# A change to a kernel

A Trainium2 kernel in raw Bass. Each change is traced through the code before it is run; then its result is given, and at the end why.

## The inputs

The reference program's inputs, by name, type and shape:

~~~text
x: float32 [4, 512, 256]
ctx_2048: float32 [4, 1024, 512]
mask_S_fk1: float32 [512]
mask_S_fk0: float32 [512]
L0_xattn_Wq: float32 [256, 1024]
L0_xattn_Wk: float32 [512, 1024]
L0_xattn_Wv: float32 [512, 1024]
L0_xattn_Wo: float32 [1024, 256]
L0_xattn_bo: float32 [256]
L0_xattn_token_indices_A: int32 [2]
L0_xattn_token_indices_B: int32 [2]
L1_xattn_wq: float32 [256, 256]
L1_xattn_wk: float32 [512, 64]
L1_xattn_wv: float32 [512, 64]
L1_xattn_wo: float32 [256, 256]
L1_xattn_norm_w: float32 [256]
L2_xattn_Wq: float32 [256, 1024]
L2_xattn_Wk: float32 [512, 1024]
L2_xattn_Wv: float32 [512, 1024]
L2_xattn_Wo: float32 [1024, 256]
L2_xattn_bo: float32 [256]
L2_xattn_token_indices_A: int32 [2]
L2_xattn_token_indices_B: int32 [2]
L3_xattn_Wq: float32 [256, 1024]
L3_xattn_Wk: float32 [512, 1024]
L3_xattn_Wv: float32 [512, 1024]
L3_xattn_Wo: float32 [1024, 256]
L3_xattn_bo: float32 [256]
L3_xattn_token_indices_A: int32 [2]
L3_xattn_token_indices_B: int32 [2]
~~~

## The kernel

This version passes the check below. Parts that the changes do not touch are left out, as marked.

~~~python
from contextlib import ExitStack
import concourse.bass as bass
from concourse import mybir
ALU = mybir.AluOpType
ACT = mybir.ActivationFunctionType
F32 = mybir.dt.float32
F16 = mybir.dt.float16
I32 = mybir.dt.int32
AX_X = mybir.AxisListType.X
P = 128
B, TQ, C = 4, 512, 256
TK, CT = 1024, 512
CQ, CK, KT, QT = C // P, CT // P, TK // P, TQ // P
LAYERS, PAIRS, HD, GD = 4, 8, 64, 16
STARTS = (0, PAIRS * B, (PAIRS + 4) * B, (2 * PAIRS + 4) * B)
N = (3 * PAIRS + 4) * B
GROUPED = 1
G0, G1 = STARTS[1], STARTS[2]
# ... lines 19 to 21 left out
HALF = 512
RING = 6
STAGES = 4
SUPPRESS = 20.0
EPS = 1e-5
WS = 64.0
VS = 16.0
QS = HD ** -0.5 / WS
GQS = GD ** -0.5 / WS
WQ0, WK0, WV0 = 0, CQ * P, (CQ + CK) * P
GK0 = 2 * CQ * P
WCOLS = WV0 + CK * P
# ... lines 34 to 40 stand in the diff
def grouped(p):
    return G0 <= p < G1
def set_of(p):
    return p // B
def layer_of_set(w):
# ... lines 46 to 48 left out
def wides(p):
    return min(p, G0) + max(p - G1, 0)
def groups(p):
    return min(max(p - G0, 0), G1 - G0)
def units(p):
    return KT * wides(p) + 2 * KT * groups(p)
def queries(p):
    return wides(p) + 2 * groups(p)
def values_before(p):
    return 2 * wides(p) + 2 * min(groups(p), B)
# ... lines 59 to 66 left out
def owner(n):
    p = max(q for q in range(n // KT + 1) if units(q) <= n)
    return p, n - units(p)
# ... lines 70 to 77 left out
def block_bias(s, i):
    first = STARTS[3] - 2
# ... lines 80 to 82 left out
def early(p):
    return p < N and not any(grouped(q) for q in (p - 2, p - 1, p)) and p >= 1
def passes(s):
    places = [[] for _ in range(8)]
    p = s + 1
    if 0 <= p < N:
        for i, u in enumerate(range(1 if early(p) else 0, 8)):
            places[i].append((p, u))
    if early(s + 2):
        places[7].append((s + 2, 0))
    return places
def turned(s):
    return 0 <= s < N - 1 and not grouped(s) and not G0 - 3 <= s < G0
# ... lines 96 to 101 stand in the diff
            if (p, u) in units_there:
                return s, i, units_there.index((p, u))
def opens(p, u):
    s, i, n = place_of(p, u)
    return turned(s) and i % 2 == 0
def closes(p, u):
    s, i, n = place_of(p, u)
    return turned(s) and i % 2 == 1
def split_sums(p):
    return not grouped(p) and not G0 - 3 <= p < G0
def splits(p):
    return wides(p) - min(max(p - (G0 - 3), 0), 3)
def added(kt):
    return max(kt, 1)
def bank_users():
    users = []
    def then(kind, p, bank=None):
        users.append((kind, p, (1 - users[-1][2] if users else 0) if bank is None else bank))
    for s in range(-2, N):
        now, nxt, far, past = 0 <= s < N, 0 <= s + 1 < N, 0 <= s + 2 < N, 0 <= s - 1 < N
# ... lines 122 to 127 left out
        if turned(s):
            def opening(i, bank):
                for p, u in passes(s)[2 * i]:
                    then("mx", units(p) + u, bank)
# ... lines 132 to 135 left out
            if past:
                then("sum" if grouped(s - 1) else "pvb", s - 1, a)
            opening(1, 1 - a)
            if past:
                then("rb" if grouped(s - 1) else "sum", s - 1, a)
            if far:
                then("q0", s + 2, 1 - a)
                if a:
                    then("k0", s + 2, 1)
                then("k1", s + 2, 0)
            if nxt:
                then("v0", s + 1, 1)
            opening(2, 0)
# ... lines 149 to 160 stand in the diff
                then("bias", 2)
                then("bias", 3)
            if rms_batch(s) is not None:
                then("ms", rms_batch(s), 0)
                then("pvb", s - 1, 1)
                then("k0", s + 2, 1)
            else:
                if past:
                    then("sum" if grouped(s - 1) else "pvb", s - 1)
                if s == -1:
                    then("v0", s + 1)
                elif far:
# ... lines 173 to 254 left out
def reaches(eng, sem, value):
    if value > 0:
        eng.wait_ge(sem, value)
def build(nc, a, out):
    with ExitStack() as ctx:
        def sb(name, shape, dt):
            return ctx.enter_context(nc.sbuf_tensor(name, shape, dt))
        def sem(name):
            return ctx.enter_context(nc.semaphore(name))
# ... lines 264 to 281 left out
        v32 = sb("v32", [P, 2, KT, P], F32)
        pt = sb("pt", [P, RING, 2 * TQ], F32)
# ... lines 284 to 286 left out
        o_h = sb("o_h", [P, TQ], F16)
        o_l = sb("o_l", [P, TQ], F16)
        nmx = sb("nmx", [P, 2, QT, 2], F32)
        nm_w = sb("nm_w", [P, QT, 2, HD], F16)
        nmg = sb("nmg", [P, 2, QT, GH], F32)
        q_part = sb("q_part", [P, TQ], F16)
# ... lines 293 to 295 left out
        sq = sb("sq", [P, CQ, TQ], F32)
        v_rms = sb("v_rms", [P, TQ], F32)
        y_rms = sb("y_rms", [P, TQ], F32)
        iota = sb("iota_sb", [P, TK], F16)
        ident = sb("ident_sb", [P, P], F16)
# ... lines 301 to 307 stand in the diff
        stage = [place.rearrange("p a n -> p (a n)").rearrange("p (c k) -> p c k", c=CK)
                 for place in (pt[:, 0:2, :], pt[:, 2:4, :], pt[:, 4:6, :], acc[:])]
        tok_i = y_rms[:, 0:12].bitcast(I32).rearrange("p (w t) -> p w t", w=3)
        tok_w = v_rms[:, 0:12].rearrange("p (w t) -> p w t", w=3)
# ... lines 312 to 318 left out
        own_t = y_rms[:].bitcast(F16)
        other_t = v_rms[:].bitcast(F16)
        halves = sq[:].rearrange("p c t -> p (c t)").bitcast(F16)
        acc_h, acc_l = halves[:, 0:2 * TQ], halves[:, 2 * TQ:4 * TQ]
        ps_st = ctx.enter_context(nc.psum_tensor("ps_st", [P, 2, 2, TQ], F32))
        ps_sm = ctx.enter_context(nc.psum_tensor("ps_sm", [P, 2, HALF], F32))
# ... lines 325 to 328 left out
        s_ctx_in = [sem(f"s_ctx_in{i}") for i in range(STAGES)]
        s_ctx_h = sem("s_ctx_h")
        s_ctx_l = [sem(f"s_ctx_l{b}") for b in range(B)]
# ... lines 332 to 354 left out
        s_v = sem("s_v")
        s_v_sb = sem("s_v_sb")
# ... lines 357 to 363 left out
        s_exp = sem("s_exp")
        s_acc = sem("s_acc")
        s_pva = sem("s_pva")
        s_pva_sb = sem("s_pva_sb")
        s_pvb = sem("s_pvb")
# ... lines 369 to 389 left out
        s_pv = sem("s_pv")
        s_g_o = sem("s_g_o")
        s_ones = sem("s_ones")
        s_wv_in = sem("s_wv_in")
        s_wv_h = sem("s_wv_h")
# ... lines 395 to 400 stand in the diff
        s_end_sum = sem("s_end_sum")
        s_end_rinv = sem("s_end_rinv")
        s_end_o = sem("s_end_o")
        s_end_o_h = sem("s_end_o_h")
        s_end_o_l0 = sem("s_end_o_l0")
        s_end_o_l1 = sem("s_end_o_l1")
        end_pv, end_sum = ps_sm[:, 0], ps_sm[:, 1]
        end_out = ps_st[:, 0]
        order = bank_users()
        place = {(kind, p): bank for kind, p, bank in order}
        def bank(kind, p):
            return ps_j[:, place[kind, p], :]
        def values_of(p):
            b = batch_of(p)
# ... lines 415 to 420 stand in the diff
        def bias_in(n):
            return bank("bias", n) if n < 16 else ps_sm[:, 1]
        def heads_in(p, u):
            if not grouped(p) and p != G1 and opens(p, u):
                return ps_sm[:, 0], bank("mx", units(p) + u)
            if not grouped(p) and p != G1 and closes(p, u):
                return ps_sm[:, 1], ps_sm[:, 0]
            src = maxima_in(p, u)
            return src[:, 0], src[:, 1]
# ... lines 430 to 441 left out
        def _(sp):
            def load_ctx(n):
                b, half = n // 2, n % 2
                if n >= STAGES:
                    sp.wait_ge(s_ctx_l[(n - STAGES) // 2], n % 2 + 1)
                sp.dma_start(stage[n % STAGES], a["ctx_t"].rearrange("b (c p) k -> b p c k", p=P)
                             [b, :, :, half * HALF:(half + 1) * HALF]).then_inc(s_ctx_in[n % STAGES], 16)
            def load_w(w, first=0, last=3):
                layer, q = layer_of_set(w), w - STARTS[layer_of_set(w)] // B
                reaches(sp, s_w_l, w)
                if layer == GROUPED:
                    parts = ((WQ0, "wq", CQ, 2 * P),) + (((GK0, "wk", CK, P),) if q == 0 else ())
                else:
                    parts = ((WK0, "wk", CK, P), (WQ0, "wq", CQ, P), (WV0, "wv", CK, P))
# ... lines 456 to 464 left out
            def build_keys(p):
                g, b = groups(p) // B, batch_of(p)
                sp.wait_ge(s_k_l, values_before(G0 + b) + 2)
# ... lines 468 to 492 left out
            for dst, name in ((ident[:], "ident"), (bo[:], "bo"), (sel[:], "sel"), (unit[:], "unit")):
                sp.dma_start(dst, a[name]).then_inc(s_const, 16)
# ... lines 495 to 519 left out
            for b in range(B - 1):
                sp.wait_ge(s_x, 2 * (N - B + b) + 2)
                sp.dma_start(of_batch(x_out, b), of_batch(x32, b)).then_inc(s_done, 16)
            for c in range(CQ):
                sp.wait_ge(s_x, 2 * (N - 1) + c + 1)
# ... lines 525 to 527 left out
        def _(pool):
            G = nc.gpsimd
            def split_x_hi(layer, b):
# ... lines 531 to 536 left out
                G.tensor_scalar(of_batch(xh, b), of_batch(x32, b), 1.0, None, ALU.mult).then_inc(s_xs_h, 1)
            def split_x_lo(layer, b):
                pool.wait_ge(s_xs_h, B * WIDE.index(layer) + b + 1)
                G.tensor_tensor(of_batch(xl, b), of_batch(x32, b), of_batch(xh, b), ALU.subtract).then_inc(s_xs, 1)
# ... lines 541 to 549 left out
            def context_lo(n):
                pool.wait_ge(s_ctx_h, n + 1)
                keys = slice(n % 2 * HALF, (n % 2 + 1) * HALF)
                G.tensor_tensor(ctx_l[:, n // 2, :, keys], stage[n % STAGES], ctx_h[:, n // 2, :, keys],
                                ALU.subtract).then_inc(s_ctx_l[n // 2], 1)
            def normed_lo(b):
                pool.wait_ge(s_xn_h, b + 1)
                pool.wait_ge(s_q, queries(G0 - B + b + 1))
                G.tensor_tensor(of_batch(xl, b), sq[:], of_batch(xh, b), ALU.subtract).then_inc(s_xs, 1)
            def add(p, kt):
                n = units(p) + kt
                total = acc[:, p % 2, :]
                pool.wait_ge(s_exp, n + 1)
                if kt == 1:
                    if p == 1:
                        pool.wait_ge(s_ctx_l[3], 2)
# ... lines 566 to 576 stand in the diff
            def column_of_ones(p, half):
                pool.wait_ge(s_v_sb, values_before(p) + 1 + half)
                v = values_of(p)[:, half * 4:half * 4 + 4, :].rearrange("p k (g c) -> p k g c", c=GV)
                G.memset(v[:, :, :, GD:GD + 1], 1.0).then_inc(s_ones, 1)
            def normalize(p):
                if grouped(p):
                    pool.wait_ge(s_sum_sb, p + 1)
                else:
                    pool.wait_ge(s_rinv, 2 * wides(p) + 2)
                if grouped(p):
                    pool.wait_ge(s_g_o, groups(p) + 1)
                else:
                    pool.wait_ge(s_o_un, wides(p) + 1)
                o = o_un[:, p % 2, :]
                G.tensor_tensor(o, o, rinv[:], ALU.mult).then_inc(s_o, 1)
            def output_lo(p):
                pool.wait_ge(s_o_h, p + 1)
                reaches(pool, s_out, 2 * p)
                G.tensor_tensor(o_l[:], o_un[:, p % 2, :], o_h[:], ALU.subtract).then_inc(s_o_l, 1)
            def last_slot():
                q = N - 2
                sums_lo(q)
                for kt in range(1, 4):
                    n, total = units(N - 1) + kt, acc[:, (N - 1) % 2, :]
                    pool.wait_ge(s_exp, n + 1)
                    if kt == 1:
                        pool.wait_ge(s_sum, N - 2)
                        first = pt[:, (n - 1) % RING, :]
                    else:
                        pool.wait_ge(s_end_add_g, kt - 1)
                        first = total
                    G.tensor_tensor(total, first, pt[:, n % RING, :], ALU.add).then_inc(s_end_add_g, 1)
                normalize(q)
                output_lo(q)
                first = slice(0, TQ // 2)
# ... lines 612 to 614 left out
            for s in range(-2, N - 1):
                now, far, past = 0 <= s < N, 0 <= s + 2 < N, 0 <= s - 1
# ... lines 617 to 625 left out
                splitting = s >= 0 and far and layer_of(s + 2) != GROUPED and s + 2 - STARTS[layer_of(s + 2)] < B
# ... lines 627 to 632 left out
                if summing:
                    add(s, 1)
                    add(s, 2)
                if turned(s):
                    add(s, 3)
                if s == G0 + 1:
                    normed_lo(rms_batch(s))
# ... lines 640 to 645 stand in the diff
                    add(s, 4)
                if rms_batch(s) is not None and s <= G0:
                    normed_lo(rms_batch(s))
                if summing:
                    add(s, 5)
                    if s - STARTS[layer_of(s)] < B:
                        add_bo(layer_of(s), batch_of(s))
                    add(s, 6)
                    add(s, 7)
# ... lines 655 to 659 left out
        def _(pe):
            MM = nc.tensor.matmul
            filled = [0]
            def take(kind, p):
# ... lines 664 to 667 left out
                if earlier:
                    before, m, _ = earlier[-1]
                    if before == "pvb":
                        pe.wait_ge(s_o_un, wides(m) + 1)
                    elif before == "pv":
                        pe.wait_ge(s_g_o, groups(m) + 1)
                    elif before == "sum" and grouped(m):
                        pe.wait_ge(s_r_q, groups(m) + 1)
                    elif before in ("sum", "rb"):
                        pe.wait_ge(s_sum_sb, m + 1)
                    elif before == "ms" and m < 2:
                        pe.wait_ge(s_xn, m + 1)
                    elif before == "ms":
# ... lines 681 to 686 stand in the diff
                        pe.wait_ge(s_pva_sb, wides(m) + 1)
                    elif before in ("out0", "out1"):
                        pe.wait_ge(s_x, 2 * m + 1 + int(before[3]))
                    elif before in ("nm0", "nm1"):
                        if grouped(m):
                            pe.wait_ge(s_tile, 2 * groups(m) + 1 + int(before[2]))
                        else:
                            pe.wait_ge(s_ext_q, wides(m) + 1)
                    elif before == "bias":
                        pe.wait_ge(s_bias_sb, m + 1)
                    elif before == "mx":
                        pe.wait_ge(s_max, m + 1)
                    else:
                        pe.wait_ge(s_q_l, queries(m) + 1 + int(before[1]))
# ... lines 701 to 707 left out
            def project_k(p, half, part=None):
                b, r, w = batch_of(p), set_of(p) % 2, GK0 if grouped(p) else WK0
                keys = slice(half * HALF, (half + 1) * HALF)
                if part != 1:
                    pe.wait_ge(s_w_l, set_of(p) + 1)
                    pe.wait_ge(s_ctx_l[b], half + 1)
# ... lines 714 to 721 left out
            def project_q(p, tile):
# ... lines 723 to 725 left out
                dst = take(f"q{tile}", p)
# ... lines 727 to 729 left out
            def project_v(p, half, tiles=range(4)):
# ... lines 731 to 738 left out
                dst = bank(f"v{half}", p)
# ... lines 740 to 744 left out
                if 3 in tiles:
                    last.then_inc(s_v, 1)
            def project_out(p, c):
                pe.wait_ge(s_o_l, p + 1)
                pe.wait_ge(s_wo_l, set_of(p) + 1)
                dst = take(f"out{c}", p)
                cc = slice(c * P, (c + 1) * P)
                products(dst, [(wo_h[:, cc], wo_l[:, cc], o_h[:], o_l[:])]).then_inc(s_out, 1)
            def maxima(p, u):
# ... lines 754 to 758 left out
                else:
                    t, half = piece(u)
                    tile = 0
                    pe.wait_ge(s_k_h, values_before(p) + 1 + half)
                    pe.wait_ge(s_q_h, queries(p) + 1)
                if p == G0 and KT <= u < KT + 2:
                    pe.wait_ge(s_exp, units(G0))
                elif p == G1 + 1 and u == 0:
                    pe.wait_ge(s_exp, units(G1))
# ... lines 768 to 776 left out
                dst = heads_in(p, u)
                for h in range(2):
                    d = slice(h * HD, (h + 1) * HD)
                    if h and halved and closes(p, u) and place_of(p, u)[2] == 0:
                        pe.wait_ge(s_max_a, KT * wides(p) + u)
# ... lines 782 to 784 left out
            def rows_of_maxima(p, tile):
                pe.wait_ge(s_nm16, p + 1)
                dst = take(f"nm{tile}", p)
# ... lines 788 to 792 left out
            def scores(p, i):
                r, layer = p % 3, layer_of(p)
                reaches(pe, s_exp, units(p) + 2 * i)
                if i == 0:
# ... lines 797 to 799 left out
                    pe.wait_ge(s_k_l, values_before(p) + 2)
# ... lines 801 to 807 left out
                pe.wait_ge(s_ext_q, wides(p) + 1)
# ... lines 809 to 816 left out
            def extra_scores(p, i):
                reaches(pe, s_exp, units(p) + 2 * i)
                if i == 0:
                    if p == G1:
                        pe.wait_ge(s_max, units(p + 1))
                    pe.wait_ge(s_ext_q, wides(p) + 1)
# ... lines 823 to 828 left out
            def turned_scores(p, i):
                r = p % 3
                if i == 0:
                    pe.wait_ge(s_q_l, queries(p) + 1)
                    pe.wait_ge(s_k_l, values_before(p) + 2)
# ... lines 834 to 841 left out
            def group_scores(p, j):
# ... lines 843 to 845 left out
                else:
                    pe.wait_ge(s_exp, units(p) + j)
                if j < 2:
                    pe.wait_ge(s_tile, 2 * groups(p) + 1 + tile)
# ... lines 850 to 854 left out
            def group_attend(p, kt):
                pe.wait_ge(s_exp, units(p) + 2 * kt + 2)
# ... lines 857 to 859 left out
                g = groups(p) // B
                for h in range(GH):
                    rows = slice(h * GV, (h + 1) * GV)
                    last = MM(bank("pv", p)[rows, :], values_of(p)[:, kt, g * GV:(g + 1) * GV],
                              pt[:, (units(p) + 2 * kt + h // 2) % RING, h % 2 * TQ:(h % 2 + 1) * TQ],
                              start=kt == 0, stop=kt == KT - 1)
                last.then_inc(s_pv, 1)
            def attend(p, part):
                pe.wait_ge(s_exp, units(p) + 4 * part + 4)
                pe.wait_ge(s_v_sb, values_before(p) + 1 + part)
# ... lines 870 to 875 stand in the diff
                last.then_inc(s_pvb if part else s_pva, 1)
            def sums(p):
                if grouped(p):
                    pe.wait_ge(s_g_o, groups(p) + 1)
                    dst = take("sum", p)
                    for t in range(QT):
                        last = MM(dst[:, t * GH:(t + 1) * GH], o_un[:, p % 2, t * P:(t + 1) * P], sel[:], start=True,
# ... lines 883 to 885 left out
                if split_sums(p):
                    pe.wait_ge(s_acc_l, splits(p) + 1)
                    dst = take("sum", p)
# ... lines 889 to 894 left out
                pe.wait_ge(s_acc, ADDS * (wides(p) + 1))
                dst = take("sum", p)
# ... lines 897 to 900 left out
            def rows_of_reciprocals(p):
                pe.wait_ge(s_r_x, groups(p) + 1)
                dst = take("rb", p)
# ... lines 904 to 906 left out
            def mean_squares(b):
                pe.wait_ge(s_sq, b + 1)
                dst = take("ms", b)
# ... lines 910 to 920 left out
            def wide_slot(s):
                now, nxt, far, past = 0 <= s < N, 0 <= s + 1 < N, 0 <= s + 2 < N, 0 <= s - 1 < N
# ... lines 923 to 986 left out
            def turned_slot(s):
                nxt, far, past = s + 1 < N, s + 2 < N, 0 <= s - 1
                places = iter(passes(s))
                def score_block(i):
                    extra_scores(s, i)
                    opening, n = next(places), block_bias(s, i)
# ... lines 993 to 1015 left out
                if far:
                    project_q(s + 2, 0)
                    if not splits_x(s):
                        project_k(s + 2, 0)
                    project_k(s + 2, 1)
                if nxt:
                    project_v(s + 1, 0)
                score_block(2)
# ... lines 1024 to 1036 stand in the diff
                maxima(s, 9)
                attend(s - 1, 1)
                maxima(s, 10)
                maxima(s, 11)
                project_k(s + 2, 0, 0)
# ... lines 1042 to 1049 left out
            def group_slot(s):
                first, last = s == G0, s == G1 - 1
# ... lines 1052 to 1121 left out
            def last_attend(*tiles):
                p = N - 1
                for kt in tiles:
                    pe.wait_ge(s_exp, units(p) + kt + 1)
                    pe.wait_ge(s_v_sb, values_before(p) + 1 + kt // 4)
# ... lines 1127 to 1129 left out
                    last.then_inc(s_end_pv, 1)
            def last_sums():
                pe.wait_ge(s_end_add_g, 3)
# ... lines 1133 to 1139 left out
            def last_slot():
# ... lines 1141 to 1147 left out
                pe.wait_ge(s_max, units(N))
# ... lines 1149 to 1176 left out
        def _(act):
            A = nc.scalar.activation
# ... lines 1179 to 1183 left out
            def context_hi(n):
                act.wait_ge(s_ctx_in[n % STAGES], 16 * (1 + n // STAGES))
                keys = slice(n % 2 * HALF, (n % 2 + 1) * HALF)
                A(ctx_h[:, n // 2, :, keys], stage[n % STAGES], ACT.Copy).then_inc(s_ctx_h, 1)
            def weights_hi(w):
                r = w % 2
                act.wait_ge(s_w_in, 16 * loads_before(w + 1))
                if w >= 2:
                    act.wait_ge(s_v, values_before(B * (w - 1)))
                    act.wait_ge(s_k, values_before(B * (w - 1)))
                    act.wait_ge(s_q, queries(B * (w - 1)))
                    if w == G1 // B + 1:
                        act.wait_ge(s_kb, 16 * builds_before(G1))
# ... lines 1197 to 1204 left out
                else:
                    A(w_h[:, r], w_raw[:], ACT.Copy, scale=WS).then_inc(s_w_h, 1)
            def group_values_hi():
                act.wait_ge(s_wv_in, 16)
                A(wv_h, wv_raw, ACT.Copy, scale=WS).then_inc(s_wv_h, 1)
            def wo_hi(w):
                act.wait_ge(s_wo_in, 16 * (w + 1))
                reaches(act, s_out, 2 * B * w)
                A(wo_h[:], wo_raw[:], ACT.Copy, scale=WS).then_inc(s_wo_h, 1)
            def keys_hi(p, half):
                r, keys = p % 3, slice(half * HALF, (half + 1) * HALF)
                act.wait_ge(s_k, values_before(p) + 1 + half)
                reaches(act, s_st, units(p - 2))
                if grouped(p):
                    A(k_h[:, r, keys], bank(f"k{half}", p), ACT.Copy, scale=flags[:, FLAG_GK:FLAG_GK + 1]
                      ).then_inc(s_k_h, 1)
                else:
                    A(k_h[:, r, keys], bank(f"k{half}", p), ACT.Copy, scale=1 / WS).then_inc(s_k_h, 1)
            def queries_hi(p, tile=0):
                act.wait_ge(s_q, queries(p) + 1 + tile)
                if grouped(p):
                    act.wait_ge(s_q_l, queries(p) + tile)
                    A(q_part[:], bank(f"q{tile}", p), ACT.Copy, scale=flags[:, FLAG_GQ:FLAG_GQ + 1]).then_inc(s_q_h, 1)
                else:
                    reaches(act, s_st, units(p - 2))
                    A(q_h[:, p % 3, :], bank("q0", p), ACT.Copy, scale=QS).then_inc(s_q_h, 1)
            def values(p, half):
                act.wait_ge(s_v, values_before(p) + 1 + half)
                if grouped(p) and batch_of(p) >= 2:
                    act.wait_ge(s_sum, p - 3)
                elif grouped(p):
                    act.wait_ge(s_pvb if half else s_pva, wides(p - 2) + 1)
                elif G1 <= p < G1 + 2:
# ... lines 1238 to 1262 stand in the diff
                if p == G1:
                    act.wait_ge(s_xs, 2 * B)
                A(acc_h, acc[:, p % 2, :], ACT.Copy).then_inc(s_acc_h, 1)
            def sums_out(p):
                if grouped(p):
                    act.wait_ge(s_rb, groups(p) + 1)
                    A(rinv[:], bank("rb", p), ACT.Copy).then_inc(s_sum_sb, 1)
                    return
                act.wait_ge(s_sum, p + 1)
                reaches(act, s_o, p)
                A(rinv[:], bank("sum", p), ACT.Copy).then_inc(s_sum_sb, 1)
            def reciprocals_out(p):
                act.wait_ge(s_r_q, groups(p) + 1)
# ... lines 1276 to 1278 left out
            def first_half_out(p):
                act.wait_ge(s_pva, wides(p) + 1)
                reaches(act, s_o_l, p - 1)
                A(o_un[:, p % 2, :], bank("pva", p), ACT.Copy).then_inc(s_pva_sb, 1)
            def group_out(p):
                act.wait_ge(s_pv, KT * (groups(p) + 1))
                reaches(act, s_o_l, p - 1)
                A(o_un[:, p % 2, :], bank("pv", p), ACT.Copy).then_inc(s_g_o, 1)
            def columns_of_maxima(p):
                reaches(act, s_nm, queries(p))
                if grouped(p):
                    act.wait_ge(s_comb, groups(p) + 1)
                    act.wait_ge(s_st, units(G0))
                    A(nmg_w.rearrange("p t h n -> p (t h) n"),
                      nmg_min.unsqueeze(2).broadcast_to([P, QT * GH, HD]), ACT.Copy).then_inc(s_nm16, 1)
                else:
                    act.wait_ge(s_max, units(p) + KT)
# ... lines 1296 to 1298 left out
            def output_hi(p):
                act.wait_ge(s_o, p + 1)
                reaches(act, s_out, 2 * p)
                A(o_h[:], o_un[:, p % 2, :], ACT.Copy).then_inc(s_o_h, 1)
            def squares(b):
# ... lines 1304 to 1306 left out
                A(sq[:], of_batch(x32, b), ACT.Square, scale=C ** -0.5).then_inc(s_sq, 1)
            def root_mean_squares(b):
                act.wait_ge(s_ms, b + 1)
                reaches(act, s_xn, b)
                if b >= 2:
                    A(v_rms[:], bank("ms", b), ACT.Copy).then_inc(s_ms_sb, 1)
                    act.wait_ge(s_ms_sb, b - 1)
                link(A(y_rms[:], means_of(b), ACT.Ln, bias=flags[:, FLAG_EPS:FLAG_EPS + 1]))
                A(y_rms[:], y_rms[:], ACT.Exp, scale=-0.5).then_inc(s_rsqrt, 1)
            def normed_hi(b):
                act.wait_ge(s_xn, b + 1)
                act.wait_ge(s_q, queries(G0 - B + b + 1))
                A(of_batch(xh, b), sq[:], ACT.Copy).then_inc(s_xn_h, 1)
            def bias_out(n):
                w, (t, half) = n // 8, piece(n % 8)
                act.wait_ge(s_bias, n + 1)
                if WIDE[w] == 2:
                    act.wait_ge(s_v, values_before(G0 + B))
                elif WIDE[w] == 3:
                    act.wait_ge(s_max, units(STARTS[3] - 1) + n % 8 + 1)
                A(bias_m[:, t, half * HALF:(half + 1) * HALF], bias_in(n), ACT.Copy).then_inc(s_bias_sb, 1)
            for dst, name in ((tok_i, "tokens"), (mask_t, "masks"), (flags[:], "flags"), (iota[:], "iota"),
                              (norm_w[:], "norm_w")):
                act.dma_start(dst, a[name]).then_inc(s_early, 16)
            def split_x_hi(b):
                act.wait_ge(s_x_in[b], 16)
                A(of_batch(xh, b), of_batch(x32, b), ACT.Copy).then_inc(s_xs_h, 1)
# ... lines 1334 to 1337 left out
            def wide_slot(s):
                now, nxt, far, past = 0 <= s < N, 0 <= s + 1 < N, 0 <= s + 2 < N, 0 <= s - 1 < N
# ... lines 1340 to 1342 left out
                def bias(*parts):
# ... lines 1344 to 1404 left out
                if nxt and has_values(s + 1):
# ... lines 1406 to 1411 left out
                if s == -2:
                    act.wait_ge(s_early, 16 * N_EARLY)
                    act.wait_ge(s_init, 1)
                    bias(0, 1)
                if now and s % B == 0:
# ... lines 1417 to 1422 stand in the diff
                def exponentials_of(i):
                    if i < 3:
                        block_bias_out(i)
                    exponentials(s, 2 * i)
# ... lines 1427 to 1432 stand in the diff
                if far and splits_x(s):
                    keys_hi(s + 2, 0)
                if grouped(s - 1):
                    reciprocals_out(s - 1)
                exponentials_of(1)
                if past:
# ... lines 1439 to 1449 stand in the diff
                if s % B == 0 and set_of(s) + 1 < N // B:
                    weights_hi(set_of(s) + 1)
                first_half_out(s)
                block_bias_out(3)
# ... lines 1454 to 1459 stand in the diff
                    wo_hi(set_of(s))
            def group_slot(s):
                first, last = s == G0, s == G1 - 1
                if first:
                    keys_hi(s + 2, 0)
# ... lines 1465 to 1467 left out
                for i in range(20 if last else 16):
                    if first:
# ... lines 1470 to 1531 left out
            def last_slot():
# ... lines 1533 to 1544 left out
                for half in range(2):
                    cols = slice(half * (TQ // 2), (half + 1) * (TQ // 2))
                    act.wait_ge(s_end_o, half + 1)
                    A(o_h[:, cols], o_un[:, p % 2, cols], ACT.Copy).then_inc(s_end_o_h, 1)
# ... lines 1549 to 1557 left out
        def _(dve):
            V = nc.vector
# ... lines 1560 to 1564 left out
            def split_lo(dst, src, scale, hi):
                return V.scalar_tensor_tensor(dst, src, scale, hi, ALU.mult, ALU.subtract)
            def flag(i):
                return flags[:, i:i + 1]
            def context_lo(n):
                dve.wait_ge(s_ctx_h, n + 1)
                keys = slice(n % 2 * HALF, (n % 2 + 1) * HALF)
                V.tensor_tensor(ctx_l[:, n // 2, :, keys], stage[n % STAGES], ctx_h[:, n // 2, :, keys],
                                ALU.subtract).then_inc(s_ctx_l[n // 2], 1)
            def weights_lo(w):
# ... lines 1575 to 1584 left out
                else:
                    split_lo(w_l[:, r], w_raw[:], WS, w_h[:, r]).then_inc(s_w_l, 1)
            def group_values_lo():
                dve.wait_ge(s_wv_h, 1)
                split_lo(wv_l, wv_raw, WS, wv_h).then_inc(s_wv_l, 1)
            def wo_lo(w):
                dve.wait_ge(s_wo_h, w + 1)
                split_lo(wo_l[:], wo_raw[:], WS, wo_h[:]).then_inc(s_wo_l, 1)
# ... lines 1593 to 1618 left out
            def keys_lo(p, half):
                r, keys = p % 3, slice(half * HALF, (half + 1) * HALF)
                dve.wait_ge(s_k_h, values_before(p) + 1 + half)
                if G1 <= p < G1 + 3:
                    dve.wait_ge(s_kb, 16 * builds_before(G1))
                to = all_keys(batch_of(p), half) if grouped(p) else k_l[:, r, keys]
                split_lo(to, bank(f"k{half}", p), 1 / WS, k_h[:, r, keys]).then_inc(s_k_l, 1)
            def queries_lo(p, tile=0):
                dve.wait_ge(s_q_h, queries(p) + 1 + tile)
                if grouped(p):
                    dve.wait_ge(s_st, units(p - 2))
                    split_lo(queries_in(p, tile), bank(f"q{tile}", p), GQS, q_part[:]).then_inc(s_q_l, 1)
                else:
                    split_lo(q_l[:, p % 3, :], bank("q0", p), QS, q_h[:, p % 3, :]).then_inc(s_q_l, 1)
# ... lines 1633 to 1653 left out
            def both_halves(p):
                dve.wait_ge(s_max, units(p + 1))
                dve.wait_ge(s_nm16, p)
                V.tensor_reduce(nmg_min, nmg[:].rearrange("p a t h -> p (t h) a"), AX_X, ALU.min
                                ).then_inc(s_comb, 1)
            def group_rows(p, tile):
                dve.wait_ge(s_nm, queries(p) + 1 + tile)
                q = queries_in(p, tile)
                V.scalar_tensor_tensor(q, bank(f"nm{tile}", p), flag(FLAG_GM), q, ALU.mult, ALU.add).then_inc(s_tile, 1)
            def extra_rows(p):
                dve.wait_ge(s_nm, queries(p) + 1)
# ... lines 1665 to 1670 stand in the diff
                o = o_un[:, p % 2, :]
                V.tensor_tensor(o, bank("pvb", p), o, ALU.add).then_inc(s_o_un, 1)
            def reciprocal_by_query(p):
                dve.wait_ge(s_sum, p + 1)
                V.reciprocal(r_q[:], bank("sum", p)[:, 0:QT * GH]).then_inc(s_r_q, 1)
            def reciprocal(p, part):
                dve.wait_ge(s_sum_sb, p + 1)
                r = rinv[:, part * 256:(part + 1) * 256]
                V.reciprocal(r, r).then_inc(s_rinv, 1)
            def add_out(p, c):
                dve.wait_ge(s_out, 2 * p + c + 1)
                reaches(dve, s_x, 2 * (p - B) + c + 1)
                if layer_of(p) in WIDE and p - STARTS[layer_of(p)] < B:
                    dve.wait_ge(s_x_bo, B * WIDE.index(layer_of(p)) + batch_of(p) + 1)
                xs = x32[:, c, batch_of(p) * TQ:(batch_of(p) + 1) * TQ]
                V.scalar_tensor_tensor(xs, bank(f"out{c}", p), 1 / (WS * VS), xs, ALU.mult, ALU.add).then_inc(s_x, 1)
# ... lines 1687 to 1712 left out
            V.tensor_tensor(bias_q[:], mask_t, sq[:, 1, :], ALU.subtract).then_inc(s_init, 1)
            def wide_slot(s):
                now, nxt, far, past = 0 <= s < N, 0 <= s + 1 < N, 0 <= s + 2 < N, 0 <= s - 1 < N
# ... lines 1716 to 1741 left out
                if s < 0:
                    if s == -1:
                        dve.wait_ge(s_ctx_l[1], 1)
# ... lines 1745 to 1760 left out
                if past:
                    add_out(s - 1, 1)
                peak()
                if nxt and not grouped(s + 1):
# ... lines 1765 to 1767 left out
                    queries_lo(s + 2, 1)
            def turned_slot(s):
                nxt, far, past = s + 1 < N, s + 2 < N, 0 <= s - 1
                places = iter(passes(s))
                def peak():
# ... lines 1773 to 1778 stand in the diff
                for w, start in ((1, 8), (2, G1 + 4)):
                    if start <= s < start + 5:
                        token_rows(w, s - start)
                if far and splits_x(s):
# ... lines 1783 to 1790 left out
                    reciprocal(s - 1, 0)
                if far:
                    queries_lo(s + 2)
                    if not splits_x(s):
# ... lines 1795 to 1814 stand in the diff
                    maxima(s, 8)
                    maxima(s, 9)
                    second_half(s - 1)
                    for u in range(10, 15):
# ... lines 1819 to 1823 left out
                for i in range(16):
                    if first:
# ... lines 1826 to 1873 left out
            def last_add(kt):
                p = N - 1
                n, total = units(p) + kt, acc[:, (p - 1) % 2, :]
                dve.wait_ge(s_exp, n + 1)
                if kt == 5:
                    dve.wait_ge(s_sum, p)
                    first = pt[:, (n - 1) % RING, :]
                else:
                    dve.wait_ge(s_end_add, kt - 5)
                    first = total
                V.tensor_tensor(total, first, pt[:, n % RING, :], ALU.add).then_inc(s_end_add, 1)
            def last_slot():
# ... lines 1886 to 1893 left out
                dve.wait_ge(s_end_pv, KT)
                dve.wait_ge(s_o_l, p - 1)
                for half in range(2):
                    cols = slice(half * (TQ // 2), (half + 1) * (TQ // 2))
                    V.reciprocal(rinv[:, cols], end_sum[:, cols]).then_inc(s_end_rinv, 1)
                    dve.wait_ge(s_end_rinv, half + 1)
                    V.tensor_tensor(o_un[:, p % 2, cols], end_pv[:, cols], rinv[:, cols], ALU.mult).then_inc(s_end_o, 1)
                add_out(p - 1, 0)
                dve.wait_ge(s_end_o_h, 2)
                V.tensor_tensor(o_l[:, cols], o_un[:, p % 2, cols], o_h[:, cols], ALU.subtract).then_inc(s_end_o_l1, 1)
                add_out(p - 1, 1)
                for c in range(CQ):
                    dve.wait_ge(s_out, 2 * p + c + 1)
                    xs = x32[:, c, batch_of(p) * TQ:(batch_of(p) + 1) * TQ]
                    V.scalar_tensor_tensor(xs, end_out[:, c], 1 / (WS * VS), xs, ALU.mult, ALU.add).then_inc(s_x, 1)
            for s in range(-2, N - 1):
                if grouped(s):
                    group_slot(s)
                elif turned(s):
                    turned_slot(s)
                else:
                    wide_slot(s)
# ... lines 1916 to 1922 stand in the diff
    flags[:, FLAG_GK] = (rows >= HD) / WS
    flags[:, FLAG_EPS] = EPS
    flags[:, FLAG_GM] = rows % HD == 3 * GD
    sel = (rows[:, None] == np.arange(GH)[None, :] * GV + GD).astype(np.float32)
    tail = np.zeros((GD, TK), np.float16)
    tail[0] = 1.0
    iota = np.tile(np.arange(TK, dtype=np.float16), (P, 1))
    return {"ident": np.eye(P, dtype=np.float16), "flags": flags, "iota": iota, "sel": sel, "tail": tail,
            "unit": np.eye(P, dtype=np.float32)}
def kernel(**inputs):
    import numpy as np
# ... lines 1934 to 1970 left out
~~~

## The check

Each version is built for the chip and then run in the instruction-level simulator with its race detector on. The run must end, and the outputs must be finite and agree with the reference within bounds. A version can fail by a data race, a semaphore race, a deadlock, NaN or inf, wrong values, a read of memory that it has not written, or a refusal by the build. The simulator fills memory that was never written with NaN and refuses most reads of bytes that still belong to an earlier tile.

## Change 1, to the kernel above

~~~diff
--- before.py
+++ after.py
@@ -34,7 +34,9 @@
 BIG = 3.0e38
 NONE = 4096
 N_CONST, N_EARLY = 4, 5
-FLAG_LO, FLAG_M, FLAG_GQ, FLAG_GK, FLAG_EPS, FLAG_GM = range(6)
+FLAG_LO, FLAG_M, FLAG_GQ, FLAG_GK, FLAG_EPS, FLAG_GM, FLAG_PS = range(7)
+PS = 1024.0
+TERM_TILES = (2, 3, 6, 7)
 ADDS = KT - 1
 def layer_of(p):
     return max(n for n in range(LAYERS) if p >= STARTS[n])
@@ -96,6 +98,12 @@
 def splits_x(s):
     p = s + 2
     return p < N and not grouped(p) and p - STARTS[layer_of(p)] < B
+def in_terms(p):
+    return p >= 1 and turned(p - 1) and turned(p) and turned(p + 1)
+def terms_before(p):
+    return sum(in_terms(i) for i in range(p))
+def parted(p, kt):
+    return in_terms(p) and kt in TERM_TILES
 def place_of(p, u):
     for s in (p - 2, p - 1):
         for i, units_there in enumerate(passes(s)):
@@ -149,12 +157,12 @@
             if past:
                 then("out0", s - 1, 1)
             then("pva", s, 0)
-            opening(3, 1)
-            if nxt:
-                then("v1", s + 1, 0)
-                then("nm0", s + 1, 1)
             if past:
                 then("out1", s - 1, 1)
+            opening(3, 0)
+            if nxt:
+                then("v1", s + 1, 1)
+                then("nm0", s + 1, 0)
             continue
         if not grouped(s):
             if s == -1:
@@ -301,7 +309,7 @@
         ones = sb("ones_sb", [P, P], F32)
         ones_h = sb("ones_h_sb", [P, HD], F16)
         bias_q = sb("bias_q", [P, TQ], F16)
-        flags = sb("flags_sb", [P, 6], F32)
+        flags = sb("flags_sb", [P, 7], F32)
         tok_f = sb("tok_f", [P, 3, 4], F32)
         bo = sb("bo_sb", [P, 3 * CQ], F32)
         norm_w = sb("norm_w_sb", [P, CQ], F32)
@@ -395,6 +403,10 @@
         s_wv_l = sem("s_wv_l")
         s_tok = sem("s_tok")
         s_done = sem("s_done")
+        s_v_l = sem("s_v_l")
+        s_p_h = sem("s_p_h")
+        s_p_l_dve = sem("s_p_l_dve")
+        s_p_l_pool = sem("s_p_l_pool")
         s_end_add_g = sem("s_end_add_g")
         s_end_add = sem("s_end_add")
         s_end_pv = sem("s_end_pv")
@@ -415,6 +427,14 @@
             if grouped(p) and b >= 2:
                 return acc[:, b - 2, :].rearrange("p (k d) -> p k d", d=P)
             return v32[:, b if grouped(p) else p % 2]
+        def whole(p, kt):
+            return pt[:, (units(p) + kt + (2 if parted(p, kt) else 0)) % RING, :]
+        def parts(p, kt):
+            both = pt[:, (units(p) + kt) % RING, :].bitcast(F16)
+            return both[:, 0:2 * TQ], both[:, 2 * TQ:4 * TQ]
+        def value_parts(p, half):
+            both = v32[:, p % 2, half * 4 + 2:half * 4 + 4, :].bitcast(F16)
+            return both[:, :, 0:P], both[:, :, P:2 * P]
         def maxima_in(p, u):
             late = G0 < p <= G1 or p == G0 and u >= KT
             return ps_st[:, u % 2] if late else ps_sm[:]
@@ -566,11 +586,15 @@
                     reaches(pool, s_sum, p - 1)
                     if G1 <= p < G1 + 2:
                         pool.wait_ge(s_pv, KT * (groups(p) + p - G1 - 1))
-                    first = pt[:, (n - 1) % RING, :]
+                    first = whole(p, 0)
                 else:
                     pool.wait_ge(s_acc, ADDS * wides(p) + kt - 1)
                     first = total
-                G.tensor_tensor(total, first, pt[:, n % RING, :], ALU.add).then_inc(s_acc, 1)
+                G.tensor_tensor(total, first, whole(p, kt), ALU.add).then_inc(s_acc, 1)
+            def probs_lo(p):
+                pool.wait_ge(s_p_h, 4 * terms_before(p) + 2)
+                hi, lo = parts(p, 3)
+                G.tensor_tensor(lo, whole(p, 3), hi, ALU.subtract).then_inc(s_p_l_pool, 1)
             def sums_lo(p):
                 pool.wait_ge(s_acc_h, splits(p) + 1)
                 G.tensor_tensor(acc_l, acc[:, p % 2, :], acc_h, ALU.subtract).then_inc(s_acc_l, 1)
@@ -640,6 +664,8 @@
                 if past:
                     normalize(s - 1)
                     output_lo(s - 1)
+                if in_terms(s):
+                    probs_lo(s)
                 if summing and not turned(s):
                     add(s, 3)
                 if summing:
@@ -681,6 +707,8 @@
                         pe.wait_ge(s_ms_sb, m - 1)
                     elif before in ("v0", "v1"):
                         pe.wait_ge(s_v_sb, values_before(m) + 1 + int(before[1]))
+                        if in_terms(m):
+                            pe.wait_ge(s_v_l, 2 * terms_before(m) + 1 + int(before[1]))
                     elif before in ("k0", "k1"):
                         pe.wait_ge(s_k_l, values_before(m) + 1 + int(before[1]))
                     elif before == "pva":
@@ -870,6 +898,20 @@
                 dst = take("pvb" if part else "pva", p)
                 for k in range(4):
                     kt = part * 4 + k
+                    if parted(p, kt):
+                        n = terms_before(p)
+                        if k == 2:
+                            pe.wait_ge(s_v_l, 2 * n + 1 + part)
+                        if kt == 3:
+                            pe.wait_ge(s_p_l_pool, n + 1)
+                        else:
+                            pe.wait_ge(s_p_l_dve, 3 * n + {2: 1, 6: 2, 7: 3}[kt])
+                        (vh, vl), (ph, pl) = value_parts(p, part), parts(p, kt)
+                        for i, (v, q) in enumerate(((vh, ph), (vh, pl), (vl, ph))):
+                            for h in range(2):
+                                last = MM(dst[h * HD:(h + 1) * HD, :], v[:, k - 2, h * HD:(h + 1) * HD],
+                                          q[:, h * TQ:(h + 1) * TQ], start=False, stop=k == 3 and i == 2)
+                        continue
                     for h in range(2):
                         last = MM(dst[h * HD:(h + 1) * HD, :], values_of(p)[:, kt, h * HD:(h + 1) * HD],
                                   pt[:, (units(p) + kt) % RING, h * TQ:(h + 1) * TQ], start=k == 0, stop=k == 3)
@@ -1024,13 +1066,13 @@
                 if past:
                     project_out(s - 1, 0)
                 attend(s, 0)
+                if past:
+                    project_out(s - 1, 1)
                 score_block(3)
                 if nxt:
                     project_v(s + 1, 1, range(0, 2))
                     rows_of_maxima(s + 1, 0)
                     project_v(s + 1, 1, range(2, 4))
-                if past:
-                    project_out(s - 1, 1)
             def first_group_slot():
                 s = G0
                 maxima(s, 8)
@@ -1238,25 +1280,56 @@
                     act.wait_ge(s_pv, KT * (groups(p - B) + 1))
                 else:
                     reaches(act, s_pvb if half else s_pva, wides(p - 2) + 1 if p >= 2 else 0)
+                if in_terms(p):
+                    A(values_of(p)[:, half * 4:half * 4 + 2, :],
+                      bank(f"v{half}", p)[:, 0:2 * P].rearrange("p (k d) -> p k d", k=2), ACT.Copy, scale=VS / WS
+                      ).then_inc(s_v_sb, 1)
+                    return
                 A(values_of(p)[:, half * 4:half * 4 + 4, :], bank(f"v{half}", p).rearrange("p (k d) -> p k d", k=4),
                   ACT.Copy, scale=VS / WS).then_inc(s_v_sb, 1)
+            def values_hi(p, half):
+                act.wait_ge(s_v, values_before(p) + 1 + half)
+                reaches(act, s_pvb if half else s_pva, wides(p - 2) + 1 if p >= 2 else 0)
+                A(value_parts(p, half)[0], bank(f"v{half}", p)[:, 2 * P:4 * P].rearrange("p (k d) -> p k d", k=2), ACT.Copy,
+                  scale=VS / WS)
+            def place_free(n, lent=True):
+                if n < RING:
+                    act.wait_ge(s_ctx_l[(STAGES + n // 2) // 2], (STAGES + n // 2) % 2 + 1)
+                    return
+                q, k = owner(n - RING)
+                if q == N - 1:
+                    act.wait_ge(s_end_pv, k + 1)
+                    act.wait_ge(s_end_add_g, added(k))
+                elif grouped(q):
+                    act.wait_ge(s_pv, KT * groups(q) + k // 2 + 1)
+                else:
+                    act.wait_ge(s_pvb if k >= 4 else s_pva, wides(q) + 1)
+                    if not parted(q, k):
+                        act.wait_ge(s_acc, ADDS * wides(q) + added(k))
+                q, k = owner(n - 2)
+                if lent and not grouped(q) and parted(q, k):
+                    act.wait_ge(s_acc, ADDS * wides(q) + added(k))
+                    if k == 3:
+                        act.wait_ge(s_p_l_pool, terms_before(q) + 1)
+                    else:
+                        act.wait_ge(s_p_l_dve, 3 * terms_before(q) + {2: 1, 6: 2, 7: 3}[k])
             def exponentials(p, j):
                 n = units(p) + j
                 act.wait_ge(s_st, n + 1)
-                if n >= RING:
-                    q, k = owner(n - RING)
-                    if q == N - 1:
-                        act.wait_ge(s_end_pv, k + 1)
-                        act.wait_ge(s_end_add_g, added(k))
-                    elif grouped(q):
-                        act.wait_ge(s_pv, KT * groups(q) + k // 2 + 1)
-                    else:
-                        act.wait_ge(s_pvb if k >= 4 else s_pva, wides(q) + 1)
-                        act.wait_ge(s_acc, ADDS * wides(q) + added(k))
-                else:
-                    act.wait_ge(s_ctx_l[(STAGES + n // 2) // 2], (STAGES + n // 2) % 2 + 1)
-                src = ps_sm[:] if grouped(p) else ps_st[:, j % 2]
-                A(pt[:, n % RING, :], src.rearrange("p h q -> p (h q)"), ACT.Exp).then_inc(s_exp, 1)
+                if grouped(p):
+                    place_free(n)
+                    A(pt[:, n % RING, :], ps_sm[:].rearrange("p h q -> p (h q)"), ACT.Exp).then_inc(s_exp, 1)
+                    return
+                if parted(p, j):
+                    place_free(n + 2, False)
+                else:
+                    place_free(n)
+                A(whole(p, j), ps_st[:, j % 2].rearrange("p h q -> p (h q)"), ACT.Exp,
+                  bias=flags[:, FLAG_PS:FLAG_PS + 1]).then_inc(s_exp, 1)
+            def probs_hi(p, j):
+                act.wait_ge(s_exp, units(p) + j + 1)
+                place_free(units(p) + j)
+                A(parts(p, j)[0], whole(p, j), ACT.Copy).then_inc(s_p_h, 1)
             def sums_hi(p):
                 act.wait_ge(s_acc, ADDS * (wides(p) + 1))
                 reaches(act, s_sum, p)
@@ -1417,6 +1490,7 @@
                     wo_hi(set_of(s))
             def turned_slot(s):
                 nxt, far, past = s + 1 < N, s + 2 < N, 0 <= s - 1
+                termed = in_terms(s)
                 def block_bias_out(i):
                     if block_bias(s, i) is not None:
                         bias_out(block_bias(s, i))
@@ -1427,6 +1501,8 @@
                     exponentials(s, 2 * i + 1)
                 if grouped(s - 1):
                     group_out(s - 1)
+                if s > 0 and in_terms(s - 1):
+                    probs_hi(s - 1, 7)
                 exponentials_of(0)
                 if past and split_sums(s - 1):
                     sums_hi(s - 1)
@@ -1439,11 +1515,18 @@
                     sums_out(s - 1)
                 if far:
                     queries_hi(s + 2)
-                    if not splits_x(s):
-                        keys_hi(s + 2, 0)
+                if termed:
+                    probs_hi(s, 2)
+                if far and not splits_x(s):
+                    keys_hi(s + 2, 0)
+                if termed:
+                    probs_hi(s, 3)
+                if far:
                     keys_hi(s + 2, 1)
                 if past:
                     output_hi(s - 1)
+                if nxt and in_terms(s + 1):
+                    values_hi(s + 1, 0)
                 if nxt:
                     values(s + 1, 0)
                 exponentials_of(2)
@@ -1454,6 +1537,10 @@
                 if nxt:
                     columns_of_maxima(s + 1)
                 exponentials_of(3)
+                if nxt and in_terms(s + 1):
+                    values_hi(s + 1, 1)
+                if termed:
+                    probs_hi(s, 6)
                 if nxt:
                     values(s + 1, 1)
                 if s % B == 0:
@@ -1665,6 +1752,15 @@
                 reaches(dve, s_st, units(p - 1))
                 V.scalar_tensor_tensor(ext_q[:, p % 2, :], bank("nm0", p), flag(FLAG_M), bias_q[:], ALU.mult, ALU.add
                                        ).then_inc(s_ext_q, 1)
+            def values_lo(p, half):
+                dve.wait_ge(s_v_sb, values_before(p) + 1 + half)
+                hi, lo = value_parts(p, half)
+                split_lo(lo, bank(f"v{half}", p)[:, 2 * P:4 * P].rearrange("p (k d) -> p k d", k=2), VS / WS, hi
+                         ).then_inc(s_v_l, 1)
+            def probs_lo(p, j):
+                dve.wait_ge(s_p_h, 4 * terms_before(p) + {2: 1, 6: 3, 7: 4}[j])
+                hi, lo = parts(p, j)
+                V.tensor_tensor(lo, whole(p, j), hi, ALU.subtract).then_inc(s_p_l_dve, 1)
             def second_half(p):
                 dve.wait_ge(s_pvb, wides(p) + 1)
                 dve.wait_ge(s_pva_sb, wides(p) + 1)
@@ -1773,6 +1869,8 @@
                     for p, u in next(places):
                         maxima(p, u)
                 peak()
+                if s > 0 and in_terms(s - 1):
+                    probs_lo(s - 1, 7)
                 peak()
                 if past and (s - 1) % B == 0:
                     wo_lo(set_of(s - 1))
@@ -1795,20 +1893,28 @@
                         keys_lo(s + 2, 0)
                 if past and not grouped(s - 1):
                     reciprocal(s - 1, 1)
+                if in_terms(s):
+                    probs_lo(s, 2)
                 if far:
                     keys_lo(s + 2, 1)
                 peak()
+                if nxt and in_terms(s + 1):
+                    values_lo(s + 1, 0)
                 peak()
                 if past:
                     add_out(s - 1, 0)
                 if s % B == 0 and set_of(s) + 1 < N // B:
                     weights_lo(set_of(s) + 1)
+                if past:
+                    add_out(s - 1, 1)
                 peak()
                 peak()
                 if nxt:
                     extra_rows(s + 1)
-                if past:
-                    add_out(s - 1, 1)
+                if in_terms(s):
+                    probs_lo(s, 6)
+                if nxt and in_terms(s + 1):
+                    values_lo(s + 1, 1)
             def group_slot(s):
                 first, last = s == G0, s == G1 - 1
                 if first:
@@ -1916,7 +2022,8 @@
             last_slot()
 def constants(np):
     rows = np.arange(P)
-    flags = np.zeros((P, 6), np.float32)
+    flags = np.zeros((P, 7), np.float32)
+    flags[:, FLAG_PS] = np.log(PS)
     flags[:, FLAG_LO] = np.isin(rows % 32, (1, 3))
     flags[:, FLAG_M] = rows % 32 == 4
     flags[:, FLAG_GQ] = GQS * (rows % HD // GD == 2)
~~~

### Trace

1. The diff, in order.
- Constants: FLAG_PS, PS = 1024, TERM_TILES (2, 3, 6, 7).
- Helpers: in_terms, terms_before, parted.
- bank_users: out1 moves ahead of opening(3), which goes to bank 0; v1 to bank 1, nm0 to bank 0.
- flags grows to 7 columns.
- New semaphores: s_v_l, s_p_h, s_p_l_dve, s_p_l_pool.
- Views whole, parts, value_parts over pt and v32.
- Pool: add reads whole; new probs_lo.
- PE: take also waits s_v_l; attend gets an fp16 branch; project_out(s-1, 1) moves up.
- ACT: values shortened; new values_hi, place_free, probs_hi; exponentials rewritten; slot order changed.
- DVE: values_lo, probs_lo, add_out(s-1, 1) moved.
- constants: log(PS).

2. Ranges. G0 = 32, G1 = (8+4)*4 = 48, N = 28*4 = 112. `turned(s)` excludes 29 to 47 and 111. `in_terms(p)` wants p-1, p and p+1 turned, so it holds for 1..27 and 49..109. First trip p = 1, first trip after the groups p = 49, last p = 109.

3. Do the places in the ring hold? Take pass p with n0 = units(p). whole(2) lies at index n0+4, whole(3) at n0+5, whole(6) at n0+8, whole(7) at n0+9; parts lie at their own index. Before whole(2), `place_free(n + 2, False)` looks at owner(n0-2), the previous pass's tile 6, and waits for s_pvb. Tile 4 later takes n0+4: its lent branch sees tile 2 at owner(n0+2) and waits for `s_acc` and `s_p_l_dve` 3n+1. Whole(6) at n0+8 replaces parts(2) after s_pva. The next pass's tile 0 at that index waits for add 6 and DVE's probs_lo 6. All reuses are covered.

4. Do the counts agree? ACT issues probs_hi 2, 3, 6, 7, four s_p_h increments per pass; the waits 4n+1, +2 (Pool), +3, +4 match. DVE issues 2, 6, then 7 in the next slot: 3n+1, 3n+2, 3n+3 match attend's table. Pool adds one s_p_l_pool per pass, and attend waits for n+1. Closed.

5. Could exponentials(s, 5) hang on Pool's probs_lo(s)? Pool first runs output_lo(s-1), which needs ACT's output_hi(s-1), issued before exponentials_of(2); normalize needs reciprocal(s-1, 1), which precedes probs_lo(s, 2) on DVE. No cycle in a middle slot such as s = 10.

6. Banks in the tail of a turned slot: out0 1, pva 0, out1 1, mx 0, v1 1, nm0 0. out1 waits for add_out(s-1, 0) through s_x; v1 waits for add_out(s-1, 1), which DVE now issues before the last two peaks. opening(3) in bank 0 waits for s_pva_sb from first_half_out, before exponentials_of(3). Consistent in the printed lines.

7. Accumulation: k = 0 starts each 64-row half; fp16 terms use start=False, and stop falls on k == 3, i == 2. The halves occupy different quadrants of the bank, which the Trainium skill's PSUM page treats as independent zero regions. Probabilities up to about 1024 fit fp16, and sums carry the same factor, so it cancels.

8. values_hi writes v32[:, p % 2] before `values` runs its own guards. Its wait is `reaches(act, s_pvb if half else s_pva, wides(p - 2) + 1 if p >= 2 else 0)`. For a middle pass p = 11: wides(9)+1 = 10, reached when pass 9 has attended; called in slot 10, so already past or near. For p = 1 the value is 0. Both good.

9. Does the same formula hold just after the groups? `values` has separate arms for this: `elif G1 <= p < G1 + 2:`, with a wait on s_pv. values_hi has none. At p = 49: wides(47) = min(47, 32) + max(47 - 48, 0) = 32, so values_hi(49, 0) waits for s_pva >= 33. Only `attend(p, 0)` of wide passes increments s_pva; group passes end in `last.then_inc(s_pv, 1)`. Passes 0..31 give 32. The 33rd comes from attend(48, 0).

10. Is values_hi(49, 0) reached before that? Slot 48 is turned, nxt holds, in_terms(49) holds. ACT's order there: exponentials_of(0), (1), queries_hi(50), keys_hi(50, 1), output_hi(47), then `values_hi(s + 1, 0)`, then `values(s + 1, 0)`. ACT stops at values_hi until attend(48, 0) completes.

11. What does PE need first? Its slot 48 runs project_v(49, 0), score_block(2), then `if past: project_out(s - 1, 0)`, then `attend(s, 0)`. past is true, with s-1 = 47. project_out(47, 0) calls `take("out0", 47)`. In bank_users, v0 of 49 is in bank 1, opening(2, 0) in bank 0, then out0 in bank 1: out0's predecessor in its bank is v0 of 49. take's v0 branch therefore waits for `s_v_sb, values_before(m) + 1` with m = 49, and for s_v_l besides, since in_terms(49).

12. Could that s_v_sb increment come from elsewhere? Values before 49 total values_before(49); the next increment is the one in values(49, 0), queued on ACT behind the blocked wait. s_v_l is worse placed still: values_lo(49, 0) on DVE waits for the same s_v_sb. The lines that filter `earlier` in take are left out, but banks alternate and the branch by kind shows a wait on the bank's previous user.

13. The cycle: ACT values_hi(49, 0) waits for PE attend(48, 0); PE stands before it at project_out(47, 0), waiting for ACT values(49, 0). Engines run their own streams in program order, so neither passes. Before the change, values(49, 0) waited on s_pv in its own arm, and no such cycle formed.

14. Weighing. The ring, counters, banks and fp16 group close on the printed waits. The one fault is certain on every schedule: at slot 48 ACT and PE wait on each other because wides(p - 2) + 1 names a wide pass still to come when p - 2 is grouped. Slots before 48 show no earlier failure. The forecast is a deadlock.

Verdict before the run: it deadlocks (chance of passing: 4 in 100).

### Result

The version deadlocked.

~~~text
DeadlockException: Deadlock detected!
simulate(): machine quiescent with 7 timeline(s) still parked — deadlock:
  Core 0: ACT waits for PE, PE waits for ACT.
  Core 0: ACT is stuck at I-43080 (Activation, kernel.py:1293): s_pva (Sem149) is 32 and must be >= 33. PE I-18621 (Matmult, kernel.py:916) would add 1, but comes 12 instructions after I-18607, where PE is stuck; 62 more instructions would add to it.
  Core 0: PE is stuck at I-18607 (EventSemaphore, just before kernel.py:734): s_v_sb (Sem139) is 74 and must be >= 75. ACT I-43083 (Activation, kernel.py:1284) would add 1, but comes 2 instructions after I-43080, where ACT is stuck; 125 more instructions would add to it.
  Core 0: SP is stuck at I-308 (DMACopy, kernel.py:477): s_w_l (Sem119) is 13 and must be >= 14. DVE I-51787 (TensorScalarPtr, kernel.py:1653) would add 1, but comes 8 instructions after I-51778, where DVE is stuck; 14 more instructions would add to it.
  Core 0: DVE is stuck at I-51778 (TensorScalarPtr, kernel.py:1653): s_v_sb (Sem139) is 74 and must be >= 75. ACT I-43083 (Activation, kernel.py:1284) would add 1, but comes 2 instructions after I-43080, where ACT is stuck; 125 more instructions would add to it.
  Core 0: PL is stuck at I-1569 (EventSemaphore, just before kernel.py:593): s_exp (Sem147) is 516 and must be >= 517. ACT I-43086 (Activation, kernel.py:1327) would add 1, but comes 4 instructions after I-43080, where ACT is stuck; 507 more instructions would add to it.
~~~

## Trying a fix

Steps 9 to 13 found it: I-43080 is `values_hi(49, 0)` wanting `s_pva` 33, and PE's I-18607 wants `s_v_sb` 75. `values_hi` needs the `G1 <= p < G1 + 2` arm that `values` has; `place_free` already separates grouped owners.

~~~diff
--- before.py
+++ after.py
@@ -1290,5 +1290,8 @@
             def values_hi(p, half):
                 act.wait_ge(s_v, values_before(p) + 1 + half)
-                reaches(act, s_pvb if half else s_pva, wides(p - 2) + 1 if p >= 2 else 0)
+                if G1 <= p < G1 + 2:
+                    act.wait_ge(s_pv, KT * (groups(p - B) + 1))
+                else:
+                    reaches(act, s_pvb if half else s_pva, wides(p - 2) + 1 if p >= 2 else 0)
                 A(value_parts(p, half)[0], bank(f"v{half}", p)[:, 2 * P:4 * P].rearrange("p (k d) -> p k d", k=2), ACT.Copy,
                   scale=VS / WS)
~~~

For p = 49 the wait becomes `s_pv` >= 8 * (13 + 1) = 112, reached when pass 45, the last grouped reader of `v32[:, 1]`, has attended. Nothing in it depends on `attend(48, 0)`, so ACT reaches `values(49, 0)`. Pass 50 keeps the plain count, 33, which pass 48 supplies. No space or count is added. The remaining risk is a second fault in slots 49 to 111, which have not run; slots 1 to 28 used the same code. Chance of passing: 83 in 100.

The patched version passed the check.

The run passed, so the deadlock is gone and slots 49 to 111 show no second fault in the simulator; it was not run on a chip. The patch cures the fault: pass 49 now waits for the last group reader of its buffer, and nothing of the change is given up. Only p = 49 uses the new arm, since `in_terms(48)` is false. The test `grouped(p - 2)` in the arm would do as well.

## Why change 1 failed

The deciding rule is in the code: each engine's stream is sequential, so a wait must not need work that stands behind another engine's wait for work which itself comes after this wait. Here the count `wides(p - 2) + 1` on `s_pva` names the buffer's previous reader only if that reader raises `s_pva`, and group passes raise `s_pv`. Before the change `values`, which wrote the values into the buffer on ACT, had its own arm for this. A chip would hang too; the Trainium skill's page on debugging hangs lists unsatisfiable semaphore waits as a cause.

The trace in hindsight. The forecast was right. Step 9 decided it, and steps 10 to 13 closed the cycle. Step 12 rested on the left-out lines of `take` that filter `earlier`; the message settles that doubt, since PE does stand waiting for `s_v_sb` ahead of the `attend` matmul. Pool's 516 is `units(48)` + 4, so four exponentials of slot 48 were done, as step 10's order implies. For the slots after 48, the ring and bank findings of steps 3 to 6 are borne out by the patched version alone, which passed.

To carry over. When a new writer of a shared buffer copies a wait from the old one, compare every arm of the old guard, and evaluate the count at the first pass after a change of pass kind, where `wides(p - 2) + 1` can name a pass still to come.
